# A change to a kernel

A Trainium2 kernel in Tile for eight cores. Each change is traced through the code before it is run; then its result is given, and at the end why.

## The reference

~~~python
import numpy as np
import jax
import jax.numpy as jnp
def _softmax(x, axis=-1):
    return jax.nn.softmax(x, axis=axis)
def _gelu(x):
    return jax.nn.gelu(x, approximate=True)
def _silu(x):
    return jax.nn.silu(x)
def _sigmoid(x):
    return jax.nn.sigmoid(x)
def _layernorm(x, axis=-1, eps=1e-05):
    m = jnp.mean(x, axis=axis, keepdims=True)
    v = jnp.var(x, axis=axis, keepdims=True)
    return (x - m) / jnp.sqrt(v + eps)
def _scatter_add(tgt, idx, src, axis=0):
    return tgt.at[idx].add(src)
def _segment_sum(src, seg, n):
    return jax.ops.segment_sum(src, seg, n)
kernel_name = 'mk_seq_postln_d1_jaxref_r4_e8eba2'
def setup_float32(seed: int=0):
    np.random.seed(seed)
    _w = jnp.asarray
    def _L0_attn_setup():
        import jax, jax.numpy as jnp
        import numpy as np
        B, N, D, BS = (2, 1024, 512, 64)
        def rms_norm(x):
            eps = jnp.asarray(jnp.finfo(x.dtype).eps, x.dtype)
            return x * jax.lax.rsqrt(jnp.mean(x * x, axis=-1, keepdims=True) + eps)
        def la_kernel(q, k, v, bs):
            b, n, d = q.shape
            T = n // bs
            qc = q.reshape(b, T, bs, d).transpose(1, 0, 2, 3)
            kc = k.reshape(b, T, bs, d).transpose(1, 0, 2, 3)
            vc = v.reshape(b, T, bs, d).transpose(1, 0, 2, 3)
            mask = jnp.tril(jnp.ones((bs, bs), q.dtype))
            def step(kv, qkv):
                qt, kt, vt = qkv
                s = jnp.einsum('bid,bjd->bij', qt, kt) * mask
                ot = jnp.einsum('bij,bjd->bid', s, vt) + jnp.einsum('bid,bde->bie', qt, kv)
                kv = kv + jnp.einsum('bjd,bje->bde', kt, vt)
                return (kv, ot)
            kv0 = jnp.zeros((b, d, d), q.dtype)
            _, o = jax.lax.scan(step, kv0, (qc, kc, vc))
            return o.transpose(1, 0, 2, 3).reshape(b, n, d)
        key = jax.random.key(0)
        ks = jax.random.split(key, 6)
        scale = 0.02
        x = jax.random.normal(ks[0], (B, N, D), jnp.float32)
        Wq = jax.random.normal(ks[1], (D, D), jnp.float32) * scale
        Wk = jax.random.normal(ks[2], (D, D), jnp.float32) * scale
        Wv = jax.random.normal(ks[3], (D, D), jnp.float32) * scale
        Wg = jax.random.normal(ks[4], (D, D), jnp.float32) * scale
        Wp = jax.random.normal(ks[5], (D, D), jnp.float32) * scale
        return {'x': x, 'Wq': Wq, 'Wk': Wk, 'Wv': Wv, 'Wg': Wg, 'Wp': Wp}
    _L0_attn_in = _L0_attn_setup()
    def _L0_ffn_setup():
        import jax, jax.numpy as jnp
        import numpy as np
        D_MODEL = 512
        D_EXPERT = 2048
        EPS = 1e-08
        def ternary_quant(w):
            scale = jnp.mean(jnp.abs(w)) + EPS
            q = jnp.clip(jnp.round(w / scale), -1.0, 1.0) * scale
            return w + jax.lax.stop_gradient(q - w)
        key = jax.random.key(0)
        k_x, k_up, k_gate, k_down = jax.random.split(key, 4)
        std_in = 1.0 / np.sqrt(D_MODEL)
        std_exp = 1.0 / np.sqrt(D_EXPERT)
        return {'x': jax.random.normal(k_x, (4, 512, D_MODEL), dtype=jnp.float32), 'W_up': jax.random.normal(k_up, (D_EXPERT, D_MODEL), dtype=jnp.float32) * std_in, 'W_gate': jax.random.normal(k_gate, (D_EXPERT, D_MODEL), dtype=jnp.float32) * std_in, 'W_down': jax.random.normal(k_down, (D_MODEL, D_EXPERT), dtype=jnp.float32) * std_exp}
    _L0_ffn_in = _L0_ffn_setup()
    _d = {'L0_attn_x': _L0_attn_in['x'], 'L0_attn_Wq': _L0_attn_in['Wq'], 'L0_attn_Wk': _L0_attn_in['Wk'], 'L0_attn_Wv': _L0_attn_in['Wv'], 'L0_attn_Wg': _L0_attn_in['Wg'], 'L0_attn_Wp': _L0_attn_in['Wp'], 'L0_ffn_W_up': _L0_ffn_in['W_up'], 'L0_ffn_W_gate': _L0_ffn_in['W_gate'], 'L0_ffn_W_down': _L0_ffn_in['W_down']}
    _x0 = _d['L0_attn_x']
    _d['L0_attn_x'] = jax.random.normal(jax.random.fold_in(jax.random.key(0), 1), (1, 4096, 512), dtype=_x0.dtype)
    del _x0
    return _d
def reference_float32(L0_attn_x, L0_attn_Wq, L0_attn_Wk, L0_attn_Wv, L0_attn_Wg, L0_attn_Wp, L0_ffn_W_up, L0_ffn_W_gate, L0_ffn_W_down):
    def _L0_attn_ref(x, Wq, Wk, Wv, Wg, Wp):
        import jax, jax.numpy as jnp
        import numpy as np
        B, N, D, BS = (2, 1024, 512, 64)
        def rms_norm(x):
            eps = jnp.asarray(jnp.finfo(x.dtype).eps, x.dtype)
            return x * jax.lax.rsqrt(jnp.mean(x * x, axis=-1, keepdims=True) + eps)
        def la_kernel(q, k, v, bs):
            b, n, d = q.shape
            T = n // bs
            qc = q.reshape(b, T, bs, d).transpose(1, 0, 2, 3)
            kc = k.reshape(b, T, bs, d).transpose(1, 0, 2, 3)
            vc = v.reshape(b, T, bs, d).transpose(1, 0, 2, 3)
            mask = jnp.tril(jnp.ones((bs, bs), q.dtype))
            def step(kv, qkv):
                qt, kt, vt = qkv
                s = jnp.einsum('bid,bjd->bij', qt, kt) * mask
                ot = jnp.einsum('bij,bjd->bid', s, vt) + jnp.einsum('bid,bde->bie', qt, kv)
                kv = kv + jnp.einsum('bjd,bje->bde', kt, vt)
                return (kv, ot)
            kv0 = jnp.zeros((b, d, d), q.dtype)
            _, o = jax.lax.scan(step, kv0, (qc, kc, vc))
            return o.transpose(1, 0, 2, 3).reshape(b, n, d)
        xn = rms_norm(x)
        q = jax.nn.silu(jnp.einsum('bnd,od->bno', xn, Wq))
        k = jax.nn.silu(jnp.einsum('bnd,od->bno', xn, Wk))
        v = jax.nn.silu(jnp.einsum('bnd,od->bno', xn, Wv))
        g = jax.nn.sigmoid(jnp.einsum('bnd,od->bno', xn, Wg))
        o = la_kernel(q, k, v, BS) * g
        return jnp.einsum('bnd,od->bno', o, Wp)
    def _L0_ffn_ref(x, W_up, W_gate, W_down):
        import jax, jax.numpy as jnp
        import numpy as np
        D_MODEL = 512
        D_EXPERT = 2048
        EPS = 1e-08
        def ternary_quant(w):
            scale = jnp.mean(jnp.abs(w)) + EPS
            q = jnp.clip(jnp.round(w / scale), -1.0, 1.0) * scale
            return w + jax.lax.stop_gradient(q - w)
        wu = ternary_quant(W_up)
        wg = ternary_quant(W_gate)
        wd = ternary_quant(W_down)
        up = jnp.einsum('bsd,ed->bse', x, wu)
        gate = jnp.einsum('bsd,ed->bse', x, wg)
        hidden = jax.nn.silu(up) * gate
        return jnp.einsum('bse,de->bsd', hidden, wd)
    x = L0_attn_x
    x = _layernorm(x + _L0_attn_ref(x, L0_attn_Wq, L0_attn_Wk, L0_attn_Wv, L0_attn_Wg, L0_attn_Wp), axis=-1)
    x = _layernorm(x + _L0_ffn_ref(x, L0_ffn_W_up, L0_ffn_W_gate, L0_ffn_W_down), axis=-1)
    return x
_drawn_inputs = setup_float32
def setup_float32(seed=0):
    import zlib
    import numpy as np
    out = dict(_drawn_inputs(seed))
    spreads = {}
    factors = {}
    for name, (base, spread) in spreads.items():
        noise = np.random.default_rng([zlib.crc32(name.encode()), seed]).standard_normal(out[name].shape)
        drawn = base * np.exp(spread * noise) if base else spread * noise
        out[name] = jnp.asarray(drawn.astype(out[name].dtype))
    for name, factor in factors.items():
        out[name] = (out[name] * factor).astype(out[name].dtype)
    return out
def setup_inputs():
    return {k: jnp.asarray(v).astype(jnp.bfloat16) for k, v in setup_float32(0).items()}
def reference(**inputs):
    out = reference_float32(**{k: v.astype(jnp.float32) for k, v in inputs.items()})
    return jax.tree.map(lambda v: v.astype(jnp.bfloat16), out)
~~~

## The kernel

This version passes the check below.

~~~python
from contextlib import ExitStack
import concourse.bass as bass
import concourse.tile as tile
from concourse import mybir
from concourse.bass_isa import ReduceOp as RED
from concourse.libnrt import PhysicalAddress, get_dma_mask_from_physical, logical_to_physical_core_id
AF = mybir.ActivationFunctionType
ALU = mybir.AluOpType
AX = mybir.AxisListType
ET = mybir.EngineType
F32 = mybir.dt.float32
BF16 = mybir.dt.bfloat16
I32 = mybir.dt.int32
MESH = ("core_a", "core_b", "hbm")
GROUPS = [list(range(8))]
RMS_EPS = 1.1920928955078125e-07
LN_EPS = 1e-5
Q_EPS = 1e-8
MAGIC = float(0x5F3759DF)
def input_shard_spec():
    return {
        "L0_attn_x": (None, MESH, None),
        "L0_attn_Wg": (("core_a", "core_b"), "hbm"),
        "L0_attn_Wp": (("core_a", "core_b"), "hbm"),
        "L0_ffn_W_up": (MESH, None),
        "L0_ffn_W_gate": (MESH, None),
        "L0_ffn_W_down": (None, MESH),
    }
def kernel(tc, ins, outs):
    nc = tc.nc
    x_d = ins["L0_attn_x"]
    out_d = outs[0]
    P = 128
    H = 256
    with (
        tc.sbuf_pool(name="sb", bufs=1) as sb,
        tc.sbuf_pool(name="wk", bufs=2) as wk,
        tc.psum_pool(name="ptp", bufs=2) as ptp,
        tc.psum_pool(name="pmm", bufs=6) as pmm,
        tc.manual_schedule(engines={ET.PE, ET.Activation, ET.DVE, ET.SP, ET.Pool}),
        ExitStack() as stack,
    ):
        def S(shape, dt, name, tag=None):
            return sb.tile(shape, dt, name=name, tag=tag or name)
        def mm_tile():
            return pmm.tile([P, 512], F32, name="mm")
        def tp_tile():
            return ptp.tile([P, 1024], BF16, name="tp")
        xT = S([P, 4, 512], BF16, "xT")
        wT = {n: S([P, 4, 512], BF16, f"w{n}T") for n in "kvq"}
        gp_nat = S([P, 2, 256], BF16, "gp_nat")
        g_loc = S([P, 264], BF16, "g_loc")
        p_loc = S([P, 256], BF16, "p_loc")
        ugT = S([P, 2, 4, 256], BF16, "ugT")
        dT = S([P, 2, 512], BF16, "dT")
        x_sb = S([P, 4, 512], BF16, "x_sb")
        xv = x_d[0].rearrange("(t p) d -> p t d", p=P)
        nc.sync.dma_start(out=x_sb[:, 0:2, :], in_=xv[:, 0:2, :])
        for c in (0, H):
            nc.sync.dma_start_transpose(out=wT["k"][:, :, c : c + H], in_=ins["L0_attn_Wk"][c : c + H, :])
        nc.sync.dma_start_transpose(out=xT[:, :, H:512], in_=x_d[0][H:512, :])
        nc.sync.dma_start_transpose(out=wT["v"][:, :, 0:H], in_=ins["L0_attn_Wv"][0:H, :])
        nc.sync.dma_start(out=x_sb[:, 2:4, :], in_=xv[:, 2:4, :])
        nc.sync.dma_start_transpose(out=wT["v"][:, :, H:512], in_=ins["L0_attn_Wv"][H:512, :])
        nc.sync.dma_start_transpose(out=wT["q"][:], in_=ins["L0_attn_Wq"][:, :])
        nc.sync.dma_start_transpose(out=ugT[:, 0], in_=ins["L0_ffn_W_up"][:, :])
        nc.sync.dma_start_transpose(out=ugT[:, 1], in_=ins["L0_ffn_W_gate"][:, :])
        nc.sync.dma_start_transpose(out=dT[:], in_=ins["L0_ffn_W_down"][:, :])
        warm = S([P, 512], BF16, "warm")
        nc.vector.memset(warm[:], 0.0)
        tiny = S([P, 1], F32, "tiny")
        nc.vector.memset(tiny[:], 1.0)
        tiny2 = S([P, 1], F32, "tiny2")
        nc.vector.memset(tiny2[:], 1.0)
        eps = S([P, 1], F32, "eps")
        nc.vector.memset(eps[:], LN_EPS)
        eps4 = S([P, 1], F32, "eps4")
        nc.vector.memset(eps4[:], 4.0 * LN_EPS)
        nc.scalar.activation(out=tiny[:], in_=tiny[:], func=AF.Silu)
        ident = S([P, P], BF16, "ident")
        nc.gpsimd.memset(ident[:], 1.0)
        nc.gpsimd.affine_select(out=ident[:], in_=ident[:], compare_op=ALU.is_equal, fill=0.0, base=0, pattern=[[1, P]], channel_multiplier=-1)
        ones = S([P, P], BF16, "ones")
        nc.vector.memset(ones[:], 1.0)
        cmask = S([P, 3 * P], BF16, "cmask")
        g_all = S([P, 8, 264], BF16, "g_all")
        p_all = S([P, 8, 2, P], BF16, "p_all")
        ug_loc = [S([P, 1024], BF16, f"ug_loc{i}") for i in range(2)]
        ug_all = [S([P, 8, 1024], BF16, f"ug_all{i}") for i in range(2)]
        dn_loc = S([P, 1024], BF16, "dn_loc")
        dn_all = S([P, 8, 1024], BF16, "dn_all")
        kv_loc = S([P, 2048], BF16, "kv_loc")
        kv_rcv = S([P, 2048], BF16, "kv_rcv")
        pf_loc = S([P, 2048], BF16, "pf_loc")
        pf_rcv = S([P, 2048], BF16, "pf_rcv")
        o_loc = [S([P, 512], BF16, f"o_loc{t}") for t in range(4)]
        o_rcv = [S([P, 7, 512], BF16, f"o_rcv{t}") for t in range(4)]
        nc.gpsimd.memset(cmask[:], 1.0)
        for b in (0, 2):
            nc.gpsimd.affine_select(out=cmask[:, b * P : (b + 1) * P], in_=cmask[:, b * P : (b + 1) * P], compare_op=ALU.is_ge, fill=0.0, base=0, pattern=[[1, P]], channel_multiplier=-1)
        nc.gpsimd.memset(pf_loc[:, 0:H], 0.0)
        def ln_mv(parts, mv=None):
            if mv is None:
                mv = wk.tile([P, 2], F32, name="mv")[:]
            st = wk.tile([P, len(parts), 6], F32, name="st", tag=f"st{len(parts)}")
            for j, z in enumerate(parts):
                nc.vector.bn_stats(out=st[:, j, :], in_=z)
            nc.vector.bn_aggr(out=mv, in_=st[:].rearrange("p a b -> p (a b)"))
            return mv
        def ln_rstd(mv, e):
            y = wk.tile([P, 1], F32, name="y")
            nc.scalar.activation(out=y[:], in_=mv[:, 1:2], func=AF.Abs_reciprocal_sqrt, bias=e[:])
            return y[:]
        def ln_nmr(mv, y):
            nb = wk.tile([P, 1], F32, name="nb")
            nc.vector.scalar_tensor_tensor(out=nb[:], in0=mv[:, 0:1], scalar=-1.0, in1=y, op0=ALU.mult, op1=ALU.mult)
            return nb
        def ln_dve(out, z, mv, y):
            nc.vector.tensor_scalar(out=out, in0=z, scalar1=mv[:, 0:1], scalar2=y, op0=ALU.subtract, op1=ALU.mult)
        def ln_act(out, z, nb, y):
            nc.scalar.activation(out=out, in_=z, func=AF.Identity, scale=y, bias=nb[:])
        def rsqrt2(y, var, e, t):
            w = wk.tile([P, 2], F32, name="rs_t")
            nc.vector.tensor_scalar(out=t, in0=var, scalar1=e, scalar2=None, op0=ALU.add)
            nc.vector.tensor_scalar(out=y.bitcast(I32), in0=t.bitcast(I32), scalar1=-0.5, scalar2=MAGIC, op0=ALU.mult, op1=ALU.add)
            for _ in range(2):
                nc.vector.tensor_tensor(out=w[:], in0=y, in1=y, op=ALU.mult)
                nc.vector.scalar_tensor_tensor(out=w[:], in0=w[:], scalar=-0.5, in1=t, op0=ALU.mult, op1=ALU.mult)
                nc.vector.scalar_tensor_tensor(out=y, in0=w[:], scalar=1.5, in1=y, op0=ALU.add, op1=ALU.mult)
        def tr4(dst_tile, srcs):
            for i, s in enumerate(srcs):
                nc.tensor.transpose(dst_tile[:, i * P : (i + 1) * P], s, ident[:])
        def evac(eng, out, in_):
            if eng == "a":
                nc.scalar.copy(out=out, in_=in_)
            else:
                nc.vector.tensor_copy(out=out, in_=in_)
        wps = mm_tile()
        def warm_up(n):
            for _ in range(n):
                nc.tensor.matmul(wps[:], lhsT=warm[:, 0:P], rhs=warm[:], start=True, stop=True)
        warm_up(5)
        ss = S([P, 4], F32, "ss")
        msq = S([P, 4], F32, "msq")
        rx = S([P, 4], F32, "rx")
        k_sb = S([P, 4, 512], BF16, "k_sb")
        v_sb = S([P, 4, 512], BF16, "v_sb")
        def x_sq(t):
            junk = wk.tile([P, 512], BF16, name="junk")
            nc.scalar.activation(out=junk[:], in_=x_sb[:, t, :], func=AF.Square, scale=512.0**-0.5, accum_out=ss[:, t : t + 1])
        def x_bn(t):
            st = wk.tile([P, 6], F32, name="st_x")
            mv = wk.tile([P, 2], F32, name="mv_x")
            nc.vector.bn_stats(out=st[:], in_=x_sb[:, t, :])
            nc.vector.bn_aggr(out=mv[:], in_=st[:])
            nc.vector.scalar_tensor_tensor(out=ss[:, t : t + 1], in0=mv[:, 0:1], scalar=mv[:, 0:1], in1=mv[:, 1:2], op0=ALU.mult, op1=ALU.add)
        def x_r(h):
            c = slice(2 * h, 2 * h + 2)
            rsqrt2(rx[:, c], ss[:, c], RMS_EPS, msq[:, c])
        dg = S([P, 512], BF16, "dg")
        rb = S([P, 512], BF16, "rb")
        xnT = S([P, 4, 512], BF16, "xnT")
        def x_rb(h):
            c = slice(h * H, (h + 1) * H)
            for t in (2 * h, 2 * h + 1):
                nc.vector.tensor_scalar(out=dg[:, t * P : (t + 1) * P], in0=ident[:], scalar1=rx[:, t : t + 1], scalar2=None, op0=ALU.mult)
            nc.gpsimd.partition_all_reduce(rb[:, c], dg[:, c], P, RED.add)
        def x_mul(h):
            c = slice(h * H, (h + 1) * H)
            for kd in range(4):
                nc.vector.tensor_tensor(out=xnT[:, kd, c], in0=xT[:, kd, c], in1=rb[:, c], op=ALU.mult)
        def silu(dst, t, ps):
            nc.scalar.activation(out=dst[:, t, :], in_=ps[:], func=AF.Silu, scale=rx[:, t : t + 1])
        def x_tr(t, n):
            for k in range(0, 4, n):
                tp = mm_tile()[:].bitcast(BF16) if t else tp_tile()
                for i in range(n):
                    nc.tensor.transpose(tp[:, i * P : (i + 1) * P], x_sb[:, t, (k + i) * P : (k + i + 1) * P], ident[:])
                nc.vector.tensor_copy(out=xT[:, k : k + n, t * P : (t + 1) * P], in_=tp[:, 0 : n * P].rearrange("p (k n) -> p k n", k=n))
        x_sq(0)
        x_sq(1)
        x_tr(0, 2)
        x_tr(1, 4)
        kp = [mm_tile() for _ in range(4)]
        def proj(nm, ps, t, lo, hi):
            for kd in range(4):
                nc.tensor.matmul(ps[:, lo:hi], lhsT=xT[:, kd, t * P : (t + 1) * P], rhs=wT[nm][:, kd, lo:hi], start=kd == 0, stop=kd == 3)
        for c in (0, H):
            for t in (0, 1):
                proj("k", kp[t], t, c, c + H)
        x_r(0)
        x_rb(0)
        for t in (2, 3):
            proj("k", kp[t], t, 0, 512)
        for t in (0, 1):
            silu(k_sb, t, kp[t])
        for i, n in enumerate("gp"):
            nc.scalar.dma_start(out=gp_nat[:, i, :], in_=ins[f"L0_attn_W{n}"][:, :])
        x_sq(2)
        x_bn(3)
        x_mul(0)
        x_r(1)
        x_rb(1)
        x_mul(1)
        vp = [mm_tile() for _ in range(4)]
        for t, c in ((0, 0), (1, 0), (2, 0), (0, H), (1, H), (3, 0), (2, H), (3, H)):
            proj("v", vp[t], t, c, c + H)
        for t in (0, 1):
            silu(v_sb, t, vp[t])
        for t in (2, 3):
            silu(k_sb, t, kp[t])
        for t in (2, 3):
            silu(v_sb, t, vp[t])
        kT = S([P, 4, 4, P], BF16, "kT", tag="wkT")
        nc.sync.dma_start_transpose(out=kT[:].rearrange("p t k n -> p (t k) n"), in_=k_sb[:].rearrange("p t d -> p (t d)"))
        gtp = tp_tile()
        tr4(gtp, [gp_nat[:, i, k * P : (k + 1) * P] for i in range(2) for k in range(2)])
        kva = S([P, 2048], BF16, "kva")
        def kv_half(h):
            for kd in range(4):
                ps = mm_tile()
                for t in (2 * h, 2 * h + 1):
                    nc.tensor.matmul(ps[:], lhsT=k_sb[:, t, kd * P : (kd + 1) * P], rhs=v_sb[:, t, :], start=t == 2 * h, stop=t == 2 * h + 1)
                sl = slice(kd * 512, (kd + 1) * 512)
                if h == 0:
                    nc.scalar.copy(out=kva[:, sl], in_=ps[:])
                else:
                    nc.vector.tensor_tensor(out=kv_loc[:, sl], in0=ps[:], in1=kva[:, sl], op=ALU.add)
        asum = S([P, 3], F32, "asum")
        junk_w = S([P, 2, 1024], BF16, "junk_w", tag="pf2")
        def abs_sum(i, w, on_act):
            out = asum[:, i : i + 1]
            w = w.rearrange("p a b -> p (a b)")
            if on_act:
                nc.scalar.activation(out=junk_w[:, i - 1], in_=w, func=AF.Abs, accum_out=out)
            else:
                nc.vector.tensor_reduce(out=out, in_=w, axis=AX.X, op=ALU.add, apply_absolute_value=True)
        nc.vector.memset(g_loc[:, 262:264], 0.0)
        nc.vector.tensor_copy(out=g_loc[:, 0:256], in_=gtp[:, 0:256])
        nc.vector.tensor_copy(out=p_loc[:], in_=gtp[:, 256:512])
        cc = stack.enter_context(tc.collective(
            replica_groups=GROUPS,
            shared_outs=[g_all[:], p_all[:], ug_all[0][:], ug_all[1][:], dn_all[:], kv_rcv[:], pf_rcv[:], *[o[:] for o in o_rcv]],
            sems=10,
        ))
        sem = list(cc.sems)
        def bcast(dst, src, s, **kw):
            inc = cc.remote_dma_broadcast_einops(dst, src, remote_sem=sem[s], **kw)
            cc.wait_inc(sem[s], inc, acquire=[dst])
        kv_half(0)
        kv_half(1)
        abs_sum(0, ugT[:, 0], False)
        abs_sum(1, ugT[:, 1], True)
        abs_sum(2, dT[:], True)
        bcast(kv_rcv[:], kv_loc[:], 1, rearrange="R p (S f) -> S p (R f)", sizes={"S": 8})
        nc.vector.tensor_copy(out=g_loc[:, 256:259], in_=asum[:])
        nc.vector.tensor_tensor(out=g_loc[:, 259:262], in0=asum[:], in1=g_loc[:, 256:259], op=ALU.subtract)
        bcast(g_all[:], g_loc[:], 0, repeat="R p f -> S p R f")
        p_inc = cc.remote_dma_broadcast_einops(p_all[:].rearrange("p r k o -> p r (k o)"), p_loc[:], remote_sem=sem[2], repeat="R p f -> S p R f")
        nc.gpsimd.tensor_scalar(out=tiny2[:], in0=tiny2[:], scalar1=1.0, scalar2=None, op0=ALU.mult)
        def tern(eng, dst, src, i):
            pos = wk.tile([P, 4, P], BF16, name="pos", tag=f"pos{eng is nc.gpsimd}")
            neg = wk.tile([P, 4, P], BF16, name="neg", tag=f"neg{eng is nc.gpsimd}")
            eng.tensor_scalar(out=pos[:], in0=src, scalar1=thr[:, i : i + 1], scalar2=None, op0=ALU.is_gt)
            eng.tensor_scalar(out=neg[:], in0=src, scalar1=nthr[:, i : i + 1], scalar2=None, op0=ALU.is_lt)
            eng.tensor_tensor(out=dst, in0=pos[:], in1=neg[:], op=ALU.subtract)
        qT = S([P, 4, 512], BF16, "qT")
        tg = S([P, 4, 512], BF16, "tg")
        def proj_t(i, ot):
            ps = mm_tile()
            for kd in range(4):
                w = wT["q"][:, kd, ot * P : (ot + 1) * P] if i == 0 else g_all[:, 2 * ot + kd // 2, (kd % 2) * P : (kd % 2 + 1) * P]
                nc.tensor.matmul(ps[:], lhsT=w, rhs=xnT[:, kd, :], start=kd == 0, stop=kd == 3)
            if i == 0:
                nc.scalar.activation(out=qT[:, ot, :], in_=ps[:], func=AF.Silu)
            else:
                nc.scalar.activation(out=tg[:, ot, :], in_=ps[:], func=AF.Tanh, scale=0.5)
        for ot in range(4):
            proj_t(0, ot)
        sps = [mm_tile(), mm_tile()]
        for kds in ((0, 1, 2), (3,)):
            for h in range(2):
                b = h * H
                for kd in kds:
                    nc.tensor.matmul(sps[h][:, 0:H], lhsT=kT[:, 2 * h, kd, :], rhs=qT[:, kd, b : b + H], start=kd == 0, stop=False)
                    nc.tensor.matmul(sps[h][:, H : H + P], lhsT=kT[:, 2 * h + 1, kd, :], rhs=qT[:, kd, b + P : b + H], start=False, stop=kd == 3)
        sh1 = S([P, 8, H], BF16, "sh1", tag="og0")
        sh2 = S([P, 8, H], BF16, "sh2", tag="wvT")
        kr = kv_rcv[:].rearrange("p (r f) -> p r f", r=8)
        pl = pf_loc[:].rearrange("p (r f) -> p r f", r=8)
        nc.vector.tensor_copy(out=sh1[:, 0], in_=kr[:, 0])
        nc.vector.tensor_tensor(out=sh1[:, 1:7], in0=kr[:, 1:7], in1=kr[:, 0:6], op=ALU.add)
        nc.vector.tensor_copy(out=pl[:, 1:3], in_=sh1[:, 0:2])
        nc.vector.tensor_tensor(out=sh2[:, 2:7], in0=sh1[:, 2:7], in1=sh1[:, 0:5], op=ALU.add)
        nc.vector.tensor_copy(out=pl[:, 3:5], in_=sh2[:, 2:4])
        nc.vector.tensor_tensor(out=pl[:, 5:6], in0=sh2[:, 4:5], in1=kr[:, 0:1], op=ALU.add)
        nc.vector.tensor_tensor(out=pl[:, 6:7], in0=sh2[:, 5:6], in1=sh1[:, 1:2], op=ALU.add)
        nc.vector.tensor_tensor(out=pl[:, 7:8], in0=sh2[:, 6:7], in1=sh2[:, 2:3], op=ALU.add)
        pf_inc = cc.remote_dma_broadcast_einops(pf_rcv[:], pf_loc[:], remote_sem=sem[2], rearrange="R p (S f) -> S p (R f)", sizes={"S": 8})
        cc.wait_inc(sem[2], p_inc + pf_inc, acquire=[pf_rcv[:], p_all[:]])
        sT = []
        for h in range(2):
            s = S([P, 3 * P], BF16, f"sT{h}")
            nc.vector.tensor_tensor(out=s[:], in0=sps[h][:, 0 : 3 * P], in1=cmask[:], op=ALU.mult)
            sT.append(s)
        for ot in range(3):
            proj_t(1, ot)
        sbp = mm_tile()
        nc.tensor.matmul(sbp[:, 0:48], lhsT=ones[:], rhs=g_all[:, :, 256:262], start=True, stop=True)
        ssw = S([P, 3], F32, "ssw")
        nc.vector.tensor_reduce(out=ssw[:], in_=sbp[:, 0:48].rearrange("p (r h c) -> p c r h", r=8, c=3), axis=AX.XY, op=ALU.add)
        scl = S([P, 3], F32, "scl")
        thr = S([P, 3], F32, "thr")
        nthr = S([P, 3], F32, "nthr")
        sgd = S([P, 1], F32, "sgd")
        nc.vector.tensor_scalar(out=scl[:], in0=ssw[:], scalar1=1.0 / 1048576.0, scalar2=Q_EPS, op0=ALU.mult, op1=ALU.add)
        nc.vector.tensor_scalar(out=thr[:], in0=scl[:], scalar1=0.5, scalar2=None, op0=ALU.mult)
        nc.vector.tensor_scalar(out=nthr[:], in0=scl[:], scalar1=-0.5, scalar2=None, op0=ALU.mult)
        nc.vector.tensor_tensor(out=sgd[:], in0=scl[:, 1:2], in1=scl[:, 2:3], op=ALU.mult)
        def ug_tern(eng, et):
            for i in range(2):
                tern(eng, ug_loc[et][:, i * 512 : (i + 1) * 512].rearrange("p (k e) -> p k e", k=4), ugT[:, i, :, et * P : (et + 1) * P], i)
            bcast(ug_all[et][:], ug_loc[et][:], 3 + et, repeat="R p f -> S p R f")
        ug_tern(nc.vector, 0)
        ug_tern(nc.gpsimd, 1)
        proj_t(1, 3)
        nc.scalar.activation(out=tiny[:], in_=tiny[:], func=AF.Abs_reciprocal_sqrt)
        og = S([P, 4, 512], BF16, "og", tag="kv_loc")
        pf2 = S([P, 2048], BF16, "pf2")
        po = {}
        def pv(h, *prs, e2s=(0, 1)):
            for pr in prs:
                if e2s[0] == 0:
                    po[h, pr] = mm_tile()
                ps = po[h, pr]
                for e2 in e2s:
                    et = 2 * pr + e2
                    c = e2 * H
                    nc.tensor.matmul(ps[:, c : c + H], lhsT=v_sb[:, 2 * h, et * P : (et + 1) * P], rhs=sT[h][:, 0:H], start=e2 == 0, stop=False)
                    nc.tensor.matmul(ps[:, c + P : c + H], lhsT=v_sb[:, 2 * h + 1, et * P : (et + 1) * P], rhs=sT[h][:, H : H + P], start=False, stop=False)
        def inter(h, pr):
            st = (pf_rcv, pf2)[h]
            ps = po[h, pr]
            for e2 in range(2):
                et = 2 * pr + e2
                c = e2 * H
                for kd in range(4):
                    nc.tensor.matmul(ps[:, c : c + H], lhsT=st[:, kd * 512 + et * P : kd * 512 + (et + 1) * P], rhs=qT[:, kd, h * H : (h + 1) * H], start=False, stop=e2 == 1 and kd == 3)
        def gate(h, pr):
            nc.vector.scalar_tensor_tensor(
                out=og[:, 2 * pr : 2 * pr + 2, h * H : (h + 1) * H],
                in0=tg[:, 2 * pr : 2 * pr + 2, h * H : (h + 1) * H],
                scalar=1.0,
                in1=po[h, pr][:].rearrange("p (e n) -> p e n", e=2),
                op0=ALU.add,
                op1=ALU.mult,
            )
        x1 = S([P, 4, 512], BF16, "x1")
        x1T = S([P, 4, 512], BF16, "x1T")
        zp = [None] * 4
        def out_proj(t, *ets):
            if 0 in ets:
                zp[t] = mm_tile()
            for et in ets:
                nc.tensor.matmul(zp[t][:], lhsT=og[:, et, t * P : (t + 1) * P], rhs=p_all[:, et // 2 :: 2, et % 2, :], start=et == 0, stop=et == 3)
        def resid(t, z=None):
            if z is None:
                z = wk.tile([P, 512], F32, name="z")[:]
            nc.vector.scalar_tensor_tensor(out=z, in0=x_sb[:, t, :], scalar=2.0, in1=zp[t][:], op0=ALU.mult, op1=ALU.add)
            return z
        def x1_tr(t, eng):
            tp = tp_tile()
            tr4(tp, [x1[:, t, kd * P : (kd + 1) * P] for kd in range(4)])
            evac(eng, x1T[:, :, t * P : (t + 1) * P], tp[:, 0:512].rearrange("p (k n) -> p k n", k=4))
        pv(0, 0, 1)
        for pr in range(2):
            inter(0, pr)
            gate(0, pr)
            c = slice(0, 512) if pr == 0 else slice(512, 2048)
            nc.vector.tensor_tensor(out=pf2[:, c], in0=pf_rcv[:, c], in1=kva[:, c], op=ALU.add)
        pv(1, 0)
        pv(1, 1, e2s=(0,))
        out_proj(0, 0, 1, 2, 3)
        out_proj(1, 0, 1, 2, 3)
        z0 = resid(0)
        mv0 = ln_mv([z0])
        y0 = ln_rstd(mv0, eps4)
        z1 = resid(1)
        nb0 = ln_nmr(mv0, y0)
        ln_act(x1[:, 0, :], z0, nb0, y0)
        pv(1, 1, e2s=(1,))
        inter(1, 0)
        gate(1, 0)
        mv1 = ln_mv([z1])
        y1 = ln_rstd(mv1, eps4)
        inter(1, 1)
        gate(1, 1)
        nb1 = ln_nmr(mv1, y1)
        ln_act(x1[:, 1, :], z1, nb1, y1)
        x1_tr(0, "d")
        out_proj(2, 0, 1)
        out_proj(3, 0, 1)
        out_proj(2, 2, 3)
        out_proj(3, 2, 3)
        x1_tr(1, "a")
        z23 = S([P, 2, 512], F32, "z23", tag="k_sb")
        mv23 = wk.tile([P, 2, 2], F32, name="mv23")
        y23 = wk.tile([P, 2], F32, name="y23")
        for i in range(2):
            resid(2 + i, z23[:, i])
        for i in range(2):
            ln_mv([z23[:, i]], mv23[:, i])
        nc.scalar.activation(out=y23[:], in_=mv23[:, :, 1], func=AF.Abs_reciprocal_sqrt, bias=eps4[:])
        nc.scalar.activation(out=tiny[:], in_=tiny[:], func=AF.Silu)
        for i in range(2):
            ln_dve(x1[:, 2 + i, :], z23[:, i], mv23[:, i], y23[:, i : i + 1])
        hT = [S([P, 4, 512], BF16, f"hT{i}", tag=n) for i, n in enumerate(("wkT", "wvT", "xT", "xnT"))]
        def ug_tiles(n):
            pu = mm_tile()
            if n <= H:
                return pu[:, 0:n], pu[:, n : 2 * n]
            return pu[:, 0:n], mm_tile()[:, 0:n]
        def ug_mm(pp, j, lo, hi, off=0):
            R, et = j % 8, j // 8
            for i, ps in enumerate(pp):
                for kd in range(4):
                    w = (i * 4 + kd) * P
                    nc.tensor.matmul(ps[:, off : off + hi - lo], lhsT=ug_all[et][:, R, w : w + P], rhs=x1T[:, kd, lo:hi], start=kd == 0, stop=kd == 3)
        def ug_act(pp, j, lo, hi):
            n = hi - lo
            gu, pg = pp
            su = wk.tile([P, 512], BF16, name="su")
            nc.scalar.activation(out=su[:, 0:n], in_=gu, func=AF.Silu, scale=scl[:, 0:1])
            nc.vector.scalar_tensor_tensor(out=hT[j // 4][:, j % 4, lo:hi], in0=pg, scalar=sgd[:], in1=su[:, 0:n], op0=ALU.mult, op1=ALU.mult)
        def up_gate(j, lo, hi):
            pp = ug_tiles(hi - lo)
            ug_mm(pp, j, lo, hi)
            ug_act(pp, j, lo, hi)
        NA = 8
        def a_blk(i, k, g):
            return hT[2 * (1 - k) + g][:, :, i * P : (i + 1) * P]
        def b_blk(k, n):
            c = (1 - k) * 512 + n * H
            return dn_all[:, :, c : c + H]
        A_SUM = [(7, (0, 1), (1, 1), ALU.subtract), (5, (0, 0), (0, 1), ALU.add), (1, (0, 0), (1, 1), ALU.add), (2, (1, 0), (1, 1), ALU.add), (6, (1, 0), (0, 0), ALU.subtract)]
        B_SUM = [(3, (0, 1), (1, 1), ALU.subtract), (4, (1, 0), (0, 0), ALU.subtract), (1, (0, 0), (1, 1), ALU.add), (7, (1, 0), (1, 1), ALU.add), (6, (0, 0), (0, 1), ALU.add)]
        sap = [S([P, 2, 8, P], BF16, f"sa{i}", tag=n) for i, n in enumerate(("k_sb", "x_sb", "pf_loc"))]
        sa = {r[0]: sap[i // 2][:, i % 2] for i, r in enumerate(A_SUM)}
        sbm = {r[0]: S([P, 8, H], BF16, f"sb{r[0]}", tag=n) for r, n in zip(B_SUM, ("qT", "tg", "v_sb", "kva", "pf2"))}
        def a_sum(i):
            m, p, q, op = A_SUM[i]
            for g in range(2):
                nc.vector.tensor_tensor(out=sa[m][:, 4 * g : 4 * g + 4], in0=a_blk(*p, g), in1=a_blk(*q, g), op=op)
        def b_sum(i):
            m, p, q, op = B_SUM[i]
            nc.vector.tensor_tensor(out=sbm[m][:], in0=b_blk(*p), in1=b_blk(*q), op=op)
        def st_a(m, k):
            if m in (3, 4):
                return a_blk(0 if m == 3 else 1, 0 if m == 3 else 1, k // 4)[:, k % 4, :]
            return sa[m][:, k]
        def st_b(m, k):
            if m in (2, 5):
                return b_blk(0 if m == 2 else 1, 0 if m == 2 else 1)[:, k, :]
            return sbm[m][:, k, :]
        pp = [ug_tiles(H), ug_tiles(H)]
        for c in (0, P):
            for j in (0, 1):
                ug_mm(pp[j], j, c, c + P, c)
        for j in (0, 1):
            ug_act(pp[j], j, 0, H)
        for j in range(2, NA - 1):
            up_gate(j, 0, H)
        x1_tr(2, "d")
        x1_tr(3, "a")
        up_gate(NA - 1, 0, H)
        for et in range(2):
            tern(nc.vector, dn_loc[:, et * 512 : (et + 1) * 512].rearrange("p (k e) -> p k e", k=4), dT[:, et].rearrange("p (k e) -> p k e", k=4), 2)
        bcast(dn_all[:], dn_loc[:], 5, repeat="R p f -> S p R f")
        for j in range(NA, 16):
            up_gate(j, 0, 512)
            if 10 <= j < 15:
                b_sum(j - 10)
        for j in range(NA):
            up_gate(j, H, 512)
            if j < 5:
                a_sum(j)
        def down(ps, t, lo, hi, first):
            for n, j in enumerate(range(16)):
                R, et = j % 8, j // 8
                nc.tensor.matmul(ps, lhsT=hT[j // 4][:, j % 4, t * P : (t + 1) * P], rhs=dn_all[:, R, et * 512 + lo : et * 512 + hi], start=first and n == 0, stop=n == 15)
        nc.scalar.activation(out=tiny[:], in_=tiny[:], func=AF.Abs_reciprocal_sqrt)
        def strassen(m):
            ps = mm_tile()
            for k in range(8):
                nc.tensor.matmul(ps[:, 0:H], lhsT=st_a(m, k), rhs=st_b(m, k), start=k == 0, stop=k == 7)
            return ps[:, 0:H]
        ov = out_d[0].rearrange("(r t p) d -> t p r d", r=8, p=P)
        def send(t):
            s = sem[6 + t]
            for arm in tc.SwitchCoreId([ET.Pool, ET.SP], n=512):
                rank = arm.logical % 8
                phys = [logical_to_physical_core_id(arm.logical - rank + r, node_id_4=arm.node_id_4, trn_type="TRN2") for r in range(8)]
                masks = [get_dma_mask_from_physical(phys[r], phys[0]) for r in range(8)]
                if rank == 0:
                    nc.sync.dma_start(out=ov[t][:, 0, :], in_=o_loc[t][:])
                    cc.wait_inc(s, sum(m.bit_count() for m in masks[1:]), acquire=[o_rcv[t][:]])
                    nc.sync.dma_start(out=ov[t][:, 1:8, :], in_=o_rcv[t][:])
                else:
                    to = PhysicalAddress.from_phys(phys[0], node_id=arm.node_id_4)
                    cc.remote_dma(o_rcv[t][:, rank - 1, :], o_loc[t][:], remote_sem=s, pid=to.pnc, routing_id=to.rid, dma_engine_mask=masks[rank])
        za = wk.tile([P, 512], F32, name="z")
        zb = wk.tile([P, 512], F32, name="z")
        za1, za2, zb1, zb2 = za[:, 0:H], za[:, H:512], zb[:, 0:H], zb[:, H:512]
        def acc(out, a, b, op=ALU.add):
            nc.vector.tensor_tensor(out=out, in0=a, in1=b, op=op)
        def finish(t, z):
            mv = ln_mv([z])
            y = ln_rstd(mv, eps)
            ln_dve(o_loc[t][:], z, mv, y)
            send(t)
        m = strassen(3)
        acc(za2, x1[:, 0, H:512], m)
        acc(zb2, x1[:, 1, H:512], m)
        m = strassen(4)
        acc(za1, x1[:, 0, 0:H], m)
        acc(zb1, x1[:, 1, 0:H], m)
        m = strassen(5)
        acc(za1, za1, m, ALU.subtract)
        acc(za2, za2, m)
        m = strassen(1)
        acc(za1, za1, m)
        acc(zb2, zb2, m)
        m = strassen(7)
        acc(za1, za1, m)
        finish(0, za[:])
        m = strassen(2)
        acc(zb1, zb1, m)
        acc(zb2, zb2, m, ALU.subtract)
        m = strassen(6)
        acc(zb2, zb2, m)
        finish(1, zb[:])
        ps = mm_tile()
        down(ps[:], 2, 0, 512, True)
        z = wk.tile([P, 512], F32, name="z")
        acc(z[:], ps[:], x1[:, 2, :])
        finish(2, z[:])
        C = 384
        zc = wk.tile([P, C], F32, name="zc")
        ps = mm_tile()
        down(ps[:, 0:C], 3, 0, C, True)
        acc(zc[:], ps[:, 0:C], x1[:, 3, 0:C])
        ps = mm_tile()
        nc.tensor.matmul(ps[:, 0 : 512 - C], lhsT=ident[:], rhs=x1[:, 3, C:512], start=True, stop=False)
        down(ps[:, 0 : 512 - C], 3, C, 512, False)
        mv = ln_mv([zc[:], ps[:, 0 : 512 - C]])
        zd = wk.tile([P, 512 - C], F32, name="zd")
        nc.vector.tensor_scalar(out=zd[:], in0=ps[:, 0 : 512 - C], scalar1=mv[:, 0:1], scalar2=None, op0=ALU.subtract)
        y = ln_rstd(mv, eps)
        nc.scalar.activation(out=o_loc[3][:, C:512], in_=zd[:], func=AF.Copy, scale=y)
        ln_dve(o_loc[3][:, 0:C], zc[:], mv, y)
        send(3)
~~~

## The check

Each version is built for the chip and then run in the instruction-level simulator with its race detector on. The run must end, and the outputs must be finite and agree with the reference within bounds. A version can fail by a data race, a semaphore race, a deadlock, NaN or inf, wrong values, a read of memory that it has not written, or a refusal by the build. The simulator fills memory that was never written with NaN and refuses most reads of bytes that still belong to an earlier tile. Tile gives a tile its slot at its first write; tiles of one tag take their slots in the order in which the code first writes them, while other ready work may be reordered; a deadlock over slots is found when the kernel is built.

## Change 1, to the kernel above

~~~diff
--- before.py
+++ after.py
@@ -323,6 +323,9 @@
             bcast(ug_all[et][:], ug_loc[et][:], 3 + et, repeat="R p f -> S p R f")
         ug_tern(nc.vector, 0)
         ug_tern(nc.gpsimd, 1)
+        for et in range(2):
+            tern(nc.gpsimd, dn_loc[:, et * 512 : (et + 1) * 512].rearrange("p (k e) -> p k e", k=4), dT[:, et].rearrange("p (k e) -> p k e", k=4), 2)
+        bcast(dn_all[:], dn_loc[:], 5, repeat="R p f -> S p R f")
         proj_t(1, 3)
         nc.scalar.activation(out=tiny[:], in_=tiny[:], func=AF.Abs_reciprocal_sqrt)
         og = S([P, 4, 512], BF16, "og", tag="kv_loc")
@@ -437,31 +440,100 @@
             ug_mm(pp, j, lo, hi)
             ug_act(pp, j, lo, hi)
         NA = 8
+        def acc(out, a, b, op=ALU.add):
+            nc.vector.tensor_tensor(out=out, in0=a, in1=b, op=op)
+        PAIRS = ((9, 10), (12, 13))
+        wsum = [S([P, 4, 2, 2, P], BF16, f"ws{i}", tag=n) for i, n in enumerate(("x_sb", "wqT"))]
+        xsum = S([P, 4, 2, H], BF16, "xsum", tag="qT")
+        def w_blk(pi, r, k):
+            j = PAIRS[pi][r]
+            return ug_all[j // 8][:, j % 8, :].rearrange("p (i k e) -> p i k e", i=2, k=4)[:, :, 2 * k : 2 * k + 2, :]
+        def x_blk(k, h):
+            return x1T[:, 2 * k : 2 * k + 2, h * H : (h + 1) * H]
+        def w_sums(eng, pi):
+            s = [wsum[pi][:, n] for n in range(4)]
+            eng.tensor_tensor(out=s[0], in0=w_blk(pi, 1, 0), in1=w_blk(pi, 1, 1), op=ALU.add)
+            eng.tensor_tensor(out=s[1], in0=s[0], in1=w_blk(pi, 0, 0), op=ALU.subtract)
+            eng.tensor_tensor(out=s[2], in0=w_blk(pi, 0, 0), in1=w_blk(pi, 1, 0), op=ALU.subtract)
+            eng.tensor_tensor(out=s[3], in0=w_blk(pi, 0, 1), in1=s[1], op=ALU.subtract)
+        def x_sums():
+            t = [xsum[:, n] for n in range(4)]
+            acc(t[0], x_blk(0, 1), x_blk(0, 0), ALU.subtract)
+            acc(t[1], x_blk(1, 1), t[0], ALU.subtract)
+            acc(t[2], x_blk(1, 1), x_blk(0, 1), ALU.subtract)
+            acc(t[3], t[1], x_blk(1, 0), ALU.subtract)
+        def pair(pi, j):
+            def prod(m):
+                ps = mm_tile()
+                a = {1: w_blk(pi, 0, 0), 2: w_blk(pi, 0, 1), 3: wsum[pi][:, 3], 4: w_blk(pi, 1, 1), 5: wsum[pi][:, 0], 6: wsum[pi][:, 1], 7: wsum[pi][:, 2]}[m]
+                b = {1: x_blk(0, 0), 2: x_blk(1, 0), 3: x_blk(1, 1), 4: xsum[:, 3], 5: xsum[:, 0], 6: xsum[:, 1], 7: xsum[:, 2]}[m]
+                for i in range(2):
+                    for k in range(2):
+                        nc.tensor.matmul(ps[:, i * H : (i + 1) * H], lhsT=a[:, i, k, :], rhs=b[:, k, :], start=k == 0, stop=k == 1)
+                return ps[:]
+            def out_a(c):
+                su = wk.tile([P, 512], BF16, name="su")
+                nc.scalar.activation(out=su[:, 0:H], in_=c[:, 0:H], func=AF.Silu, scale=scl[:, 0:1])
+                return su
+            def out_v(r, h, c, su):
+                j = PAIRS[pi][r]
+                nc.vector.scalar_tensor_tensor(out=hT[j // 4][:, j % 4, h * H : (h + 1) * H], in0=c[:, H:512], scalar=sgd[:], in1=su[:, 0:H], op0=ALU.mult, op1=ALU.mult)
+            uu = S([P, 2, 512], F32, f"uu{pi}", tag=("kv_loc", "pf_loc")[pi])
+            cx = S([P, 2, 512], F32, f"cx{pi}", tag=("og0", "k_sb")[pi])
+            u2, u3, c11, c22 = uu[:, 0], uu[:, 1], cx[:, 0], cx[:, 1]
+            s1 = wk.tile([P, 512], F32, name="z")[:]
+            p1 = prod(1)
+            nc.scalar.copy(out=s1, in_=p1)
+            p2 = prod(2)
+            acc(c11, s1, p2)
+            s00 = out_a(c11)
+            p6 = prod(6)
+            acc(u2, s1, p6)
+            p5 = prod(5)
+            out_v(0, 0, c11, s00)
+            c12 = s1
+            acc(c12, u2, p5)
+            pp = ug_tiles(512)
+            ug_mm(pp, j, 0, 512)
+            p7 = prod(7)
+            p4 = prod(4)
+            p3 = prod(3)
+            ug_act(pp, j, 0, 512)
+            acc(u3, u2, p7)
+            acc(c22, u3, p5)
+            s11 = out_a(c22)
+            acc(u3, u3, p4, ALU.subtract)
+            s10 = out_a(u3)
+            out_v(1, 1, c22, s11)
+            acc(c12, c12, p3)
+            s01 = out_a(c12)
+            out_v(1, 0, u3, s10)
+            out_v(0, 1, c12, s01)
         def a_blk(i, k, g):
             return hT[2 * (1 - k) + g][:, :, i * P : (i + 1) * P]
         def b_blk(k, n):
             c = (1 - k) * 512 + n * H
             return dn_all[:, :, c : c + H]
-        A_SUM = [(7, (0, 1), (1, 1), ALU.subtract), (5, (0, 0), (0, 1), ALU.add), (1, (0, 0), (1, 1), ALU.add), (2, (1, 0), (1, 1), ALU.add), (6, (1, 0), (0, 0), ALU.subtract)]
-        B_SUM = [(3, (0, 1), (1, 1), ALU.subtract), (4, (1, 0), (0, 0), ALU.subtract), (1, (0, 0), (1, 1), ALU.add), (7, (1, 0), (1, 1), ALU.add), (6, (0, 0), (0, 1), ALU.add)]
-        sap = [S([P, 2, 8, P], BF16, f"sa{i}", tag=n) for i, n in enumerate(("k_sb", "x_sb", "pf_loc"))]
-        sa = {r[0]: sap[i // 2][:, i % 2] for i, r in enumerate(A_SUM)}
-        sbm = {r[0]: S([P, 8, H], BF16, f"sb{r[0]}", tag=n) for r, n in zip(B_SUM, ("qT", "tg", "v_sb", "kva", "pf2"))}
-        def a_sum(i):
-            m, p, q, op = A_SUM[i]
+        def a_sum(n):
+            s = [sap[n // 2][:, n % 2] for n in range(4)]
             for g in range(2):
-                nc.vector.tensor_tensor(out=sa[m][:, 4 * g : 4 * g + 4], in0=a_blk(*p, g), in1=a_blk(*q, g), op=op)
-        def b_sum(i):
-            m, p, q, op = B_SUM[i]
-            nc.vector.tensor_tensor(out=sbm[m][:], in0=b_blk(*p), in1=b_blk(*q), op=op)
+                c = slice(4 * g, 4 * g + 4)
+                p, q, op = ((a_blk(1, 0, g), a_blk(1, 1, g), ALU.add), (s[0][:, c], a_blk(0, 0, g), ALU.subtract), (a_blk(0, 0, g), a_blk(1, 0, g), ALU.subtract), (a_blk(0, 1, g), s[1][:, c], ALU.subtract))[n]
+                acc(s[n][:, c], p, q, op)
+        sbm = []
+        def b_sum(eng, n):
+            sbm.append(S([P, 8, H], BF16, f"sb{n}", tag=("tg", "v_sb", "kva", "pf2")[n])[:])
+            p, q = ((b_blk(0, 1), b_blk(0, 0)), (b_blk(1, 1), sbm[0]), (b_blk(1, 1), b_blk(0, 1)), (sbm[min(n, 1)], b_blk(1, 0)))[n]
+            eng.tensor_tensor(out=sbm[n], in0=p, in1=q, op=ALU.subtract)
         def st_a(m, k):
-            if m in (3, 4):
-                return a_blk(0 if m == 3 else 1, 0 if m == 3 else 1, k // 4)[:, k % 4, :]
-            return sa[m][:, k]
+            if m in (1, 2, 4):
+                return a_blk(m // 4, int(m > 1), k // 4)[:, k % 4, :]
+            n = {5: 0, 6: 1, 7: 2, 3: 3}[m]
+            return sap[n // 2][:, n % 2, k]
         def st_b(m, k):
-            if m in (2, 5):
-                return b_blk(0 if m == 2 else 1, 0 if m == 2 else 1)[:, k, :]
-            return sbm[m][:, k, :]
+            if m in (1, 2, 3):
+                return b_blk(int(m > 1), m // 3)[:, k, :]
+            return sbm[{5: 0, 6: 1, 7: 2, 4: 3}[m]][:, k]
         pp = [ug_tiles(H), ug_tiles(H)]
         for c in (0, P):
             for j in (0, 1):
@@ -473,16 +545,19 @@
         x1_tr(2, "d")
         x1_tr(3, "a")
         up_gate(NA - 1, 0, H)
-        for et in range(2):
-            tern(nc.vector, dn_loc[:, et * 512 : (et + 1) * 512].rearrange("p (k e) -> p k e", k=4), dT[:, et].rearrange("p (k e) -> p k e", k=4), 2)
-        bcast(dn_all[:], dn_loc[:], 5, repeat="R p f -> S p R f")
-        for j in range(NA, 16):
-            up_gate(j, 0, 512)
-            if 10 <= j < 15:
-                b_sum(j - 10)
+        for pi in range(2):
+            w_sums(nc.gpsimd, pi)
+        x_sums()
+        up_gate(8, 0, 512)
+        pair(0, 11)
+        pair(1, 14)
+        up_gate(15, 0, 512)
+        for i in range(4):
+            b_sum(nc.gpsimd, i)
+        sap = [S([P, 2, 8, P], BF16, f"sa{i}", tag=n) for i, n in enumerate(("x_sb", "wqT"))]
         for j in range(NA):
             up_gate(j, H, 512)
-            if j < 5:
+            if j < 4:
                 a_sum(j)
         def down(ps, t, lo, hi, first):
             for n, j in enumerate(range(16)):
@@ -511,33 +586,33 @@
         za = wk.tile([P, 512], F32, name="z")
         zb = wk.tile([P, 512], F32, name="z")
         za1, za2, zb1, zb2 = za[:, 0:H], za[:, H:512], zb[:, 0:H], zb[:, H:512]
-        def acc(out, a, b, op=ALU.add):
-            nc.vector.tensor_tensor(out=out, in0=a, in1=b, op=op)
         def finish(t, z):
             mv = ln_mv([z])
             y = ln_rstd(mv, eps)
             ln_dve(o_loc[t][:], z, mv, y)
             send(t)
+        uw = S([P, 2, H], F32, "uw", tag="og0")
+        s1, u2 = uw[:, 0], uw[:, 1]
+        m = strassen(1)
+        nc.scalar.copy(out=s1, in_=m)
+        acc(za1, x1[:, 0, 0:H], m)
+        m = strassen(2)
+        acc(za1, za1, m)
+        m = strassen(6)
+        acc(u2, s1, m)
+        m = strassen(5)
+        acc(za2, u2, m)
+        acc(zb2, x1[:, 1, H:512], m)
+        acc(za2, za2, x1[:, 0, H:512])
         m = strassen(3)
-        acc(za2, x1[:, 0, H:512], m)
-        acc(zb2, x1[:, 1, H:512], m)
+        acc(za2, za2, m)
+        finish(0, za[:])
+        m = strassen(7)
+        acc(u2, u2, m)
+        acc(zb2, zb2, u2)
+        acc(zb1, x1[:, 1, 0:H], u2)
         m = strassen(4)
-        acc(za1, x1[:, 0, 0:H], m)
-        acc(zb1, x1[:, 1, 0:H], m)
-        m = strassen(5)
-        acc(za1, za1, m, ALU.subtract)
-        acc(za2, za2, m)
-        m = strassen(1)
-        acc(za1, za1, m)
-        acc(zb2, zb2, m)
-        m = strassen(7)
-        acc(za1, za1, m)
-        finish(0, za[:])
-        m = strassen(2)
-        acc(zb1, zb1, m)
-        acc(zb2, zb2, m, ALU.subtract)
-        m = strassen(6)
-        acc(zb2, zb2, m)
+        acc(zb1, zb1, m, ALU.subtract)
         finish(1, zb[:])
         ps = mm_tile()
         down(ps[:], 2, 0, 512, True)
~~~

### Trace

1. The diff, hunk by hunk.
   - Hunk 1: the two `tern` calls on `dn_loc` and `bcast(dn_all[:], dn_loc[:], 5, ...)` move up behind `ug_tern(nc.gpsimd, 1)` and go from DVE to Pool. Touched: `dT`, `dn_loc`, `dn_all`, `sem[5]`, wk tags `posTrue`/`negTrue`.
   - Hunk 2: adds `acc`, `wsum` (tags `x_sb`, `wqT`), `xsum` (`qT`), `w_sums`, `x_sums` and `pair`, with `uu` (`kv_loc`, `pf_loc`), `cx` (`og0`, `k_sb`), wk `z` and `su`, and nine `mm` tiles per pair. `a_sum`/`b_sum`/`st_a`/`st_b` are rewritten.
   - Hunk 3: the j = 8..15 loop becomes `up_gate(8)`, `pair(0, 11)`, `pair(1, 14)`, `up_gate(15)`. `b_sum` goes to Pool, `sap` takes tags `x_sb`, `wqT`, and `a_sum` runs for j < 4.
   - Hunk 4: the final products are combined in a new order, with `uw` (tag `og0`).

2. Early `dn` broadcast. Are its inputs ready? `tern` reads `dT`, loaded by DMA at the start, and `thr[:, 2:3]`/`nthr`, written by DVE just above. `dn_loc` is written in halves et = 0, 1 (columns 0..511, 512..1023), then sent. `dn_all` has its own tag and is not accessed before, so a peer's early write lands on no live data. `sem[5]` is used only here: 0 to 4 serve the other broadcasts and `6 + t` gives 6..9, within `sems=10`. The wait travels inside `bcast`. Closed.

3. Does Pool now block anyone in a circle? Pool needs `thr`, which needs `sbp`, issued on PE before this point. Every core sends `dn` without needing anything that follows it, so a wait there, on whichever engine it sits, is met. The Pool operands are SBUF only, and `ug_tern(nc.gpsimd, 1)` has the same `[P,4,128]` form. Closed.

4. Bytes per tag. `wsum` is 4·2·2·128·2 = 4096, `xsum` 4·2·256·2 = 4096, `uu` and `cx` 2·512·4 = 4096, `sap` 2·8·128·2 = 4096, `sb{n}` 8·256·2 = 4096, `uw` 2·256·4 = 2048. The holders `x_sb`, `wqT`, `qT`, `kv_loc`, `pf_loc`, `sh1`, `k_sb`, `tg`, `v_sb`, `kva` and `pf2` are each 4096. There is no growth.

5. Slot chains, bufs=1. Does any first write wait on a later instruction of its own engine?
   - `x_sb`: last read by `resid(3)` on DVE; then `wsum[0]` written on Pool, last read by `prod(3)` of pair 0 on PE; then `sa0` written by `a_sum(0)` on DVE, later.
   - `wqT`: last read by `proj_t(0, 3)`; then `wsum[1]`; then `sa1` at `a_sum(2)`, after pair 1.
   - `qT`: last read by `inter(1, 1)`; then `xsum`.
   - `kv_loc`: `kv_loc`, `og` (last read `out_proj(3, 2, 3)`), `uu0`. `pf_loc`: the remote send reads it, then `uu1`.
   - `og0`: `sh1`, `cx0`, `uw`. `k_sb`: `k_sb`, `z23` (last read `ln_dve`), `cx1`.
   - `tg`, `v_sb`, `kva`, `pf2`: all read out before `hT` work, then `sb0..sb3` on Pool.
   Each predecessor's last access is earlier in the code, and none depends on the waiter. Closed.

6. The wk tag `z`, bufs=2: first writes go `z0`, `z1`, `s1` of pair 0, `s1` of pair 1, `za`, `zb`, `z`. `za` takes pair 0's slot, finished at `out_v(0, 1, c12, s01)`. `zb` is first written by `acc(zb2, x1[:, 1, H:512], m)`, taking pair 1's slot. The last `z` waits for `finish(0)`, which precedes it on DVE. Closed.

7. The wk tag `su`, bufs=2, is the tightest queue. ACT writes s00, the `ug_act` tile, s11, s10, s01. s11 needs s00 freed by `out_v(0, 0, ...)`, ahead on DVE. s10 needs `ug_act`'s DVE product, also ahead. s01 needs s11 freed by `out_v(1, 1, c22, s11)`, which DVE runs before `acc(c12, c12, p3)`. s01 reads `c12` anyway, so its producer comes first. `up_gate` or the next pair then needs s10, freed by `out_v(1, 0, ...)`. No cycle.

8. PSUM `mm`, bufs=6. In a pair the first writes are p1, p2, p6, p5, up, gate (six), then p7, p4, p3. p7 can take p1's bank, freed by `nc.scalar.copy(out=s1, in_=p1)`; p4 p2's, freed by `acc(c11, s1, p2)`; p3 p6's, freed by `acc(u2, s1, p6)`. p5 stays until `acc(c22, u3, p5)`, which needs only p7, already issued on PE. Then the next p1 gets a bank. Each DVE add has at most one PSUM input. Closed.

9. Accumulation in `prod`: for i = 0, k = 0,1 fill columns 0..255; then i = 1 starts columns 256..511 in the same bank. The Trainium skill's PSUM page says a first matmul clears bits over the bank but leaves data; group 0 is finished by then, so its sums stay. Closed.

10. Shapes in `pair`. `w_blk` for j = 9: `ug_all[1][:, 1, :]` seen as i=2, k=4, e=128, cut to `[P,2,2,128]`; `a[:, i, k, :]` is `[P,128]`. The index (i·4 + kd)·128 agrees with `ug_mm`. `x_blk(k, h)` is `[P,2,256]`, rhs `[P,256]`. `w_sums` has three free dimensions, of which k and e are contiguous; SBUF on both sides, partition 0. Legal.

11. Algebra of `pair`, r = row tile, h = token half. S1 = A21+A22, S2 = S1−A11, S3 = A11−A21, S4 = A12−S2 in `wsum` 0..3. T1 = B12−B11, T2 = B22−T1, T3 = B22−B12, T4 = T2−B21 in `xsum` 0..3. The products pick A11·B11, A12·B21, S4·B22, A22·T4, S1·T1, S2·T2, S3·T3. Check C21: P1+P6+P7−P4 is `u3` after the subtraction, sent to `out_v(1, 0, ...)`. C22 = P1+P6+P7+P5 goes to (1,1); C12 = P1+P6+P5+P3 to (0,1); C11 to (0,0). All four agree.

12. `c12 = s1` reuses the fp32 tile: is `s1` still needed? Its readers `acc(c11, s1, p2)` and `acc(u2, s1, p6)` precede `acc(c12, u2, p5)`. `c22` reads `u3`, before `u3` has p4 subtracted. `out_a(c22)` and `out_v(1, 1, c22, ...)` read it unmodified. Closed.

13. Coverage of `hT[2]`, `hT[3]`: j = 8, (9, 10), 11, (12, 13), 14, 15, all 512 columns each. Up sits in columns 0..255 and gate in 256..511, as `out_a` and `out_v` read. Closed.

14. Down projection. `a_blk(i, 0, g)` is `hT[2+g]`, paired with `b_blk(0, n)` at column 512, that is et = 1. `st_a` gives A11, A12, A22 for m = 1, 2, 4; `st_b` gives B11, B21, B22 for 1, 2, 3. The sum maps are 5:0, 6:1, 7:2 with 3:3 for A and 4:3 for B. `a_sum` n = 0..3 completes by j = 3 and reads only columns 0..255, complete before that loop. In `b_sum`, `sbm[min(n, 1)]` is in range even for n = 0, since the append comes first. Chained sums touch the same partitions on Pool, so no cross-core read arises.

15. Final sums. `za1` = x1+P1+P2. `za2` = P1+P6+P5+x1+P3. `zb2` = x1+P5 then +(P1+P6+P7). `zb1` = x1+(P1+P6+P7)−P4. All parts are written before `finish(0)` and `finish(1)`. `send` still runs t = 0..3 in order.

16. Precision: ternary sums reach at most ±4, exact in bf16. `xsum`, `sap` and `sbm` round to bf16 with up to four terms, somewhat more than the two-term sums before, on part of the tiles, and the accumulators are fp32. The residual and layernorm keep this relatively small. The exact bound is not printed; a miss looks unlikely.

17. Weighing: no order, slot, value or legality fault was found. The riskiest access is the double read of p5 with the two-slot `su` ring; `acc(c22, u3, p5)` and `out_v(1, 1, c22, s11)` before `acc(c12, c12, p3)` close it. The remaining doubt is rounding. A pass is forecast.

Verdict before the run: it passes the check (chance of passing: 87 in 100).

### Result

The version passed the check.

## Why change 1 passed

A near version gave wrong values:

~~~text
AssertionError: relative error 1.844938e-01 > 2e-2
assert 0.18449376416524643 < 0.02
~~~

From that version to this one:

~~~diff
--- before.py
+++ after.py
@@ -503,5 +503,5 @@
             acc(c22, u3, p5)
             s11 = out_a(c22)
-            acc(u3, u3, p4)
+            acc(u3, u3, p4, ALU.subtract)
             s10 = out_a(u3)
             out_v(1, 1, c22, s11)
@@ -613,5 +613,5 @@
         acc(zb1, x1[:, 1, 0:H], u2)
         m = strassen(4)
-        acc(zb1, zb1, m)
+        acc(zb1, zb1, m, ALU.subtract)
         finish(1, zb[:])
         ps = mm_tile()
~~~

The place that the near version broke is the sign of the fourth product. In `pair`, `acc(t[3], t[1], x_blk(1, 0), ALU.subtract)` stores T4 = T2−B21, that is B22−B12+B11−B21, so P4 = A22·T4 contains −A22·B21. The wanted block is C21 = A21·B11+A22·B21. Expanding P1+P6+P7 leaves A21·B11+A22·(B22−B12+B11), so only subtracting P4 gives C21. `acc(u3, u3, p4, ALU.subtract)` does that.

The down projection has the same form: `b_sum` with n = 3 forms `sbm[1]` minus `b_blk(1, 0)`, and `acc(zb1, zb1, m, ALU.subtract)` removes `strassen(4)`.

The near version added P4 in both lines, an error of 2·P4. One line spoils `hT` for j = 10 and 13 in columns 0..255; the other spoils columns 0..255 of `zb`, the sum for token tile 1, and the layernorm in `finish(1, zb[:])` carries that into the whole row through the mean and variance. All values stay finite and no ordering changes, hence only "relative error 1.844938e-01 > 2e-2". The share of each line was not run separately. The deciding rule is algebra on the printed code; no skill page is needed.

The other risks close too: `su`, `z` and `mm` slots are freed by instructions that come earlier in the code, and every Strassen `acc` has at most one PSUM input.

On a chip. No chip run of this version is shown, and a pass in the simulator leaves that open.

The trace in hindsight. The forecast was right. Step 11 decided it for `pair`: it records T4 = T2−B21 and P4 subtracted, though C21 is not expanded. For the down projection step 15 records P4 subtracted, but step 14 does not write out the sign of B21 in `b_sum`. Step 16 is false in "`xsum`, `sap` and `sbm` round to bf16": `sbm` holds differences of ternary `dn_all` blocks, integers of magnitude at most 4, exact in bf16; only `xsum` and `sap` round. Step 17 named the reads of p5 and the `su` ring as riskiest; the near run shows that the sign of P4 decides the values. Step 3 left open where the `dn` wait sits; the wait itself holds no engine, and it gates later accesses of `dn_all`. The pass settles step 16's doubt: the rounding stays within the bound.

To carry over. When a matrix product is rewritten in Strassen-Winograd form, expand each output block with the stored operand sums as the code signs them, and check that every product enters with the matching sign in each place the scheme is used.
